# A change to a kernel

A Trainium2 kernel in raw Bass for eight cores. Each change is traced through the code before it is run; then its result is given, and at the end why.

## The inputs

From the reference program:

~~~python
kernel_name = 'mk_decoder_preln_d2_seqx_r8_25a1ff'
~~~

The reference program's inputs, by name, type and shape, before any split over the cores:

~~~text
x: float32 [16, 256, 128]
ctx_1024: float32 [16, 64, 128]
itok_BxSx64_0_2047: int32 [16, 256, 64]
mask_Bx1xSxS2_fk1: float32 [16, 1, 256, 64]
L0_attn_Wkv: float32 [128, 2048]
L0_attn_bkv: float32 [2048]
L0_attn_Wq: float32 [128, 1024]
L0_attn_bq: float32 [1024]
L0_attn_Wp: float32 [1024, 128]
L0_attn_bp: float32 [128]
L0_xattn_W_q: float32 [128, 128]
L0_xattn_W_kv_down: float32 [128, 128]
L0_xattn_W_kv_up: float32 [256, 128]
L0_xattn_W_out: float32 [128, 128]
L0_ffn_ln_scale: float32 [128]
L0_ffn_ln_bias: float32 [128]
L0_ffn_gate_w: float32 [8, 128]
L0_ffn_Wg: float32 [8, 128, 256]
L0_ffn_Wu: float32 [8, 128, 256]
L0_ffn_Wd: float32 [8, 256, 128]
L0_ffn_sWg: float32 [128, 256]
L0_ffn_sWu: float32 [128, 256]
L0_ffn_sWd: float32 [256, 128]
L1_attn_f_in_w: float32 [644, 128]
L1_attn_f_conv_w: float32 [384, 4]
L1_attn_f_conv_b: float32 [384]
L1_attn_f_dt_bias: float32 [4]
L1_attn_f_A_log: float32 [4]
L1_attn_f_Dp: float32 [4]
L1_attn_f_norm_w: float32 [256]
L1_attn_f_out_w: float32 [128, 256]
L1_attn_b_in_w: float32 [644, 128]
L1_attn_b_conv_w: float32 [384, 4]
L1_attn_b_conv_b: float32 [384]
L1_attn_b_dt_bias: float32 [4]
L1_attn_b_A_log: float32 [4]
L1_attn_b_Dp: float32 [4]
L1_attn_b_norm_w: float32 [256]
L1_attn_b_out_w: float32 [128, 256]
L1_xattn_W_q: float32 [128, 1024]
L1_xattn_W_k: float32 [128, 1024]
L1_xattn_W_v: float32 [128, 1024]
L1_xattn_W_o: float32 [1024, 128]
L1_ffn_gate_w: float32 [128, 8]
L1_ffn_gate_b: float32 [8]
L1_ffn_expert_w: float32 [8, 128, 128]
L1_ffn_expert_b: float32 [8, 128]
~~~

## The kernel

This version passes the check below. Parts that the changes do not touch are left out, as marked.

~~~python
from contextlib import ExitStack
import concourse.bass as bass
from concourse import mybir
F32 = mybir.dt.float32
F32R = mybir.dt.float32r
I32 = mybir.dt.int32
BF16 = mybir.dt.bfloat16
ALU = mybir.AluOpType
ACT = mybir.ActivationFunctionType
AX = mybir.AxisListType.X
LN_EXP = "natural_log_exp_and_others"
NCORES = 8
P = 128
BALL, S, D = 16, 256, 128
B = BALL // NCORES
U = S // P
NT = B * U
TOK = NT * P
K = 64
EPS = 1e-5
class Scope:
    def __init__(self, nc, stack, prefix, sems):
        self.nc, self.stack, self.prefix, self.sems = nc, stack, prefix, sems
    def sb(self, name, shape, dt=F32):
        return self.stack.enter_context(self.nc.sbuf_tensor(f"{self.prefix}_{name}", shape, dt))
    def ps(self, name, shape, dt=F32):
        return self.stack.enter_context(self.nc.psum_tensor(f"{self.prefix}_{name}", shape, dt))
    def sem(self, name):
        self.sems.append(self.nc.alloc_semaphore(f"{self.prefix}_{name}"))
        return self.sems[-1]
def bcast(ap, n, where):
    return ap.unsqueeze(where).to_broadcast(list(ap.shape[:where]) + [n] + list(ap.shape[where:]))
def product(pe, out, lhsT, rhs):
# ... lines 34 to 39 stand in the diff
        self.eps = m.sb("eps", [P, 1])
        self.n_counted = self.n_norms = 0
    def set_eps(self, pool):
        pool.memset(self.eps[:, :], EPS).then_inc(self.eps_ready, 1)
class Norm:
    def __init__(self, m, name, n, sems):
        self.n, self.sems = n, sems
        self.stats = m.sb(f"{name}_stats", [P, n, 6])
        self.mv = m.sb(f"{name}_mean_var", [P, n, 2])
        self.ln = m.sb(f"{name}_ln_var", [P, n])
        self.rstd = m.sb(f"{name}_rstd", [P, n])
        self.base = sems.n_counted
        sems.n_counted += 2 * n
        sems.n_norms += 1
        self.nth = sems.n_norms
    def count(self, dve, x, t):
# ... lines 56 to 60 left out
    def invert(self, act):
        if self.nth == 1:
            act.wait_ge(self.sems.eps_ready, 1)
        act.wait_ge(self.sems.counted, self.base + 2 * self.n)
        act.activation(self.ln[:, :], self.mv[:, :, 1], ACT.Ln, bias=self.sems.eps[:, 0:1]).then_inc(self.sems.inverted, 1)
        act.wait_ge(self.sems.inverted, 2 * self.nth - 1)
        act.activation(self.rstd[:, :], self.ln[:, :], ACT.Exp, scale=-0.5).then_inc(self.sems.inverted, 1)
# ... lines 68 to 71 left out
class Weights:
    def __init__(self, m, dram, groups):
        self.m, self.dram, self.groups = m, dram, groups
        self.loaded = {group: m.sem(f"{group}_loaded") for group in groups}
        self.on_chip = {n: m.sb(f"w_{n}", list(dram[n].shape), dram[n].dtype) for names in groups.values() for n in names}
    def __getitem__(self, name):
        return self.on_chip[name]
    def start(self, sp, group):
        for name in self.groups[group]:
            every = tuple(slice(None) for _ in self.dram[name].shape)
            sp.dma_start(self.on_chip[name][every], self.dram[name]).then_inc(self.loaded[group], 16)
    def wait(self, eng, group):
        eng.wait_ge(self.loaded[group], 16 * len(self.groups[group]))
def row_counter(m, w, bias):
# ... lines 86 to 135 left out
    def unpack(dve):
# ... lines 137 to 148 left out
        dve.tensor_scalar(bias[:, :, :], named, 0.0, NEVER, ALU.is_equal, ALU.mult).then_inc(counted, 1)
# ... lines 150 to 152 left out
    def finish_bias(dve):
        dve.wait_ge(logged, 1)
        dve.wait_ge(counted, 2)
        dve.tensor_tensor(bias[:, :, :], bias[:, :, :], log, ALU.add).then_inc(counted, 1)
        dve.wait_ge(counted, 3)
    return count_rows, unpack, take_logs, finish_bias
def self_attention(nc, block, stack, x, ident, w, sems, own_norm, all_norm, next_norm, bias):
    H, HD = 16, 64
    HP = H // 2
    Q = B * H
    PP = P // BALL
    NALL = S // PP
    NCH = len(all_norm)
    CT = NALL // NCH
    HT = NALL // U
    NTURN = NALL // 4
    NSTEP = HT // 2
    SCALE = 1.0 / HD**0.5
    m = Scope(nc, stack, "sa", sems)
    xall = m.sb("x_all", [P, NALL, D])
    xallT = m.sb("x_all_T", [D, NALL, P])
    xn = m.sb("xn", [P, NT, D])
    qbias = m.sb("q_bias", [D, H])
    one = m.sb("one", [1, P])
    crow = m.sb("const_row", [1, D])
    qk = m.sb("queries", [D, S // 2, B, H, 2])
    spread = m.sb("spread", [P, HT, 2, 2, BALL])
    oT = qk[:, :, :, :, :].rearrange("d s b h e -> d (s b h e)").rearrange("d (b h s) -> d b h s", b=B, h=H)
    count_rows, unpack_counts, take_logs, finish_bias = row_counter(m, w, bias)
    with ExitStack() as until_queries:
        early = Scope(nc, until_queries, "sa", sems)
        wqT, wkT = early.sb("wqT", [P, HP, D]), early.sb("wkT", [P, HP, D])
# ... lines 185 to 190 stand in the diff
    rowmax = m.sb("rowmax", [P, 2 * HT])
    rowsum = m.sb("rowsum", [P, 2 * HT])
    rinv = m.sb("rinv", [P, 2 * HT])
    HALVES = 2
    IN = HT // HALVES
    ps_o = m.ps("ps_o", [P, 4, 512])
    ps_s = [m.ps(f"ps_s{u}", [P, 512]) for u in range(2)]
    ps_x = [m.ps(f"ps_x{n}", [P, 512]) for n in range(2)]
    own_ready, own_turned, own_high, own_low = (m.sem(n) for n in ("own_ready", "own_turned", "own_high", "own_low"))
    a_mm, a_high, a_low, qbias_mm, qbias_ready = (m.sem(n) for n in ("a_mm", "a_high", "a_low", "qbias_mm", "qbias_ready"))
    crow_mm, crow_ready, q_mm, q_ready, m_mm, m_ready = (m.sem(n) for n in ("crow_mm", "crow_ready", "q_mm", "q_ready", "m_mm", "m_ready"))
# ... lines 202 to 215 stand in the diff
    def o_view(u, half, k):
        at = P * u + PP * IN * half
        return oT[:, :, :, at : at + PP * IN].rearrange("d b h (i k e) -> d k (b h) i e", k=PP // 2, e=2)[:, k, :, :, :]
    def o_bank(u, half, k):
        return psum_bank[o_banks[u][half][k]].rearrange("d (i e q) -> d q i e", e=2, q=Q)
    OWN_TILES = 5
    def normalise(eng, n, tiles, ready):
        for g in tiles:
            tile = xall[:, CT * n + g, :]
            all_norm[n].tile(eng, tile, tile, g).then_inc(ready, 1)
    @block.sync
# ... lines 227 to 234 stand in the diff
            if name not in ("own", "sa_bq"):
# ... lines 236 to 241 stand in the diff
        for n in range(NCH):
            all_norm[n].ready(pool)
# ... lines 244 to 270 stand in the diff
            if last >= OWN_TILES:
                pe.wait_ge(xn_pool, (CT - OWN_TILES) * n + last + 1 - OWN_TILES)
            if j >= 2:
                pe.wait_ge(xallT_ready, j - 1)
            else:
                pe.wait_ge(qbias_ready, 1)
# ... lines 277 to 309 stand in the diff
                    for e in range(2):
                        s2, i_all = PP // 2 * (HT * u + i) + k, HT * u + i
                        mm = pe.matmul(ps_s[u][Q * k : Q * k + Q, BALL * (2 * i + e) : BALL * (2 * i + e) + BALL],
                                       qk[:, s2, :, :, e].rearrange("d b h -> d (b h)"),
                                       xallT[:, i_all, BALL * (2 * k + e) : BALL * (2 * k + e) + BALL],
# ... lines 315 to 361 stand in the diff
                for k in range(4):
                    rows, i_u = slice(2 * BALL * k, 2 * BALL * k + 2 * BALL), IN * half + i
                    mm = pe.matmul(psum_bank[o_banks[u][half][k]][:, 2 * Q * i : 2 * Q * i + 2 * Q], xall[rows, HT * u + i_u, :],
                                   probsT[rows, u, i_u, :], start=True, stop=True)
# ... lines 366 to 371 stand in the diff
                at_bank, at = place(h)
                mm = pe.matmul(y, oT[:, b, h, P * u : P * u + P], mh[:, at_bank, at, :], start=False, stop=(n == H - 1))
            if b == B - 1:
# ... lines 375 to 380 stand in the diff
        project(0, 1)
        project(1, 0)
        project(1, 1)
    @block.scalar
    def _(act):
        act.preload_act_table_set(LN_EXP)
        own_norm.invert(act)
        act.wait_ge(own_turned, 1)
        act.activation(xnT[:, 0, :], ps_s[1][:, :], ACT.Copy).then_inc(own_high, 1)
# ... lines 390 to 456 stand in the diff
    @block.vector
    def _(dve):
        w.wait(dve, "own")
        for t in range(NT):
            own_norm.count(dve, x[:, t, :], t)
        own_norm.finish(dve)
        own_norm.ready(dve)
        for t in range(NT):
            own_norm.tile(dve, xn[:, t, :], x[:, t, :], t).then_inc(own_ready, 1)
        def statistics(n):
            dve.wait_ge(all_loaded[n], 16)
            for g in range(CT):
                all_norm[n].count(dve, xall[:, CT * n + g, :], g)
            all_norm[n].finish(dve)
        def apply(n):
            all_norm[n].ready(dve)
            normalise(dve, n, range(OWN_TILES), xn_ready)
        def split_a(n):
            dve.wait_ge(a_high, n + 1)
            dve.tensor_tensor(ah[:, 1, n, :, :], ps_o[:, n, :].rearrange("p (c d) -> p c d", d=D), ah[:, 0, n, :, :],
# ... lines 477 to 494 stand in the diff
            if u:
                dve.wait_ge(soft, 6 * u)
# ... lines 497 to 502 stand in the diff
            dve.reciprocal(rinv[:, :], rowsum[:, :]).then_inc(soft, 1)
            dve.wait_ge(soft, 6 * u + 4)
            dve.wait_ge(zeroed, 2)
            if u:
                dve.wait_ge(probsT_ready, u)
            for e in range(2):
                pick = lambda ap: ap.rearrange("p (i e) t -> p i e t", e=2)[:, :, e, :]
                dve.tensor_tensor(spread[:, :, e, e, :], pick(probs[:, :, :]),
                                  pick(bcast(rinv[:, :], BALL, 2)), ALU.mult).then_inc(soft, 1)
            dve.wait_ge(soft, 6 * u + 6)
            dve.transpose(probsT[:, u, :, :].rearrange("p i (e q) -> p i e q", e=2),
                          spread[:, :, :, :, :].rearrange("p i e f t -> p i e (f t)")).then_inc(probsT_ready, 1)
        def add(u):
            dve.wait_ge(projected, u + 1)
            some = slice(B * u, B * u + B)
            dve.tensor_tensor(x[:, some, :], x[:, some, :], psum_bank[y_bank[u]][:, 0 : B * D].rearrange("p (b d) -> p b d", b=B),
# ... lines 519 to 529 left out
class ExpertHalves:
    def __init__(self, keep, w):
        self.raw = [w["ge_wg"], w["ge_wu"]]
        _, self.experts, f = w.dram["ge_wg"].shape
# ... lines 534 to 538 left out
        self.parts = [(n, slice(e, e + 3)) for e in range(0, self.experts, 3) for n in range(2)]
# ... lines 540 to 552 left out
    def copy_high(self, act, i):
        n, some = self.parts[i]
        act.activation(self.halves[n][:, 0, some, :], self.raw[n][:, some, :], ACT.Copy).then_inc(self.high, 1)
    def subtract(self, pool, i):
        n, some = self.parts[i]
        pool.wait_ge(self.high, i + 1)
        pool.tensor_tensor(self.halves[n][:, 1, some, :], self.raw[n][:, some, :], self.halves[n][:, 0, some, :], ALU.subtract).then_inc(self.low, 1)
class CrossContext:
    H, HD = 16, 64
    HP = H // 2
    SCALE = 1.0 / HD**0.5
    def __init__(self, keep, w):
        self.w = w
        self.keyed = keep.sb("keyed", [D, B, self.H, K])
        self.valued = keep.sb("valued", [P, B, self.HP, D])
        self.mask = keep.sb("mask_scaled", [P, NT, K])
    def begin(self, m):
        self.blocks = {n: m.sb(f"{n}_blocks", [P, B, self.HP, 2, K]) for n in ("key", "value")}
# ... lines 571 to 580 left out
    def project(self, pe, which):
# ... lines 582 to 586 left out
        for c in range(self.HP):
# ... lines 588 to 591 left out
    def copy_blocks(self, act, which, half):
        act.wait_ge(self.zeroed, 2)
        act.wait_ge(self.project_mm, (2 if which == "value" else 0) + half + 1)
        for e in range(2):
            rows = slice(K * e, K * e + K)
            src = self.banks[half][rows, :].rearrange("p (c b k) -> p c b k", c=4, b=B)
            act.activation(self.blocks[which][rows, :, 4 * half : 4 * half + 4, e, :].rearrange("p b c k -> p c b k"), src,
                           ACT.Copy).then_inc(self.block_ready, 1)
    def fold(self, pe, j):
# ... lines 601 to 608 left out
        else:
            b, half = (j - 4) // 2, (j - 4) % 2
            for i in range(4):
                c = 4 * half + i
# ... lines 613 to 615 left out
    def copy_folded(self, act, j):
        act.wait_ge(self.fold_mm, j + 1)
        bank = self.banks[j % 2]
        if j < 4:
            op = act.activation(self.keyed[:, :, 4 * j : 4 * j + 4, :].rearrange("p b (c e) k -> p c b (e k)", c=2),
                                bank[:, :].rearrange("p (c b k) -> p c b k", c=2, b=B), ACT.Copy, scale=self.SCALE)
        else:
            b, half = (j - 4) // 2, (j - 4) % 2
            op = act.activation(self.valued[:, b, 4 * half : 4 * half + 4, :], bank[:, :].rearrange("p (c d) -> p c d", d=D), ACT.Copy)
        op.then_inc(self.folded, 1)
def gathered_attention(nc, block, stack, x, ident, w, sems, norm, next_norm, bias, halves, cross):
    H, HD = 16, 8
    HP, VW = H // 2, 2 * (HD + 1)
    SCALE = 1.0 / HD**0.5
    HK = H * K
# ... lines 631 to 633 left out
    keys = m.sb("keys", [P, B, H, K])
    vals = m.sb("vals", [P, B, HP, VW])
    xn = m.sb("xn", [P, B, U, D])
    xnT = m.sb("xnT", [P, B, U * P])
    qT = m.sb("qT", [P, B, U * P])
    logits = m.sb("logits", [P, 2, H, K])
    rowmax = m.sb("rowmax", [P, 2, H])
    shifted = m.sb("shifted", [P, 2, H, K])
    probs = m.sb("probs", [P, 2, HK])
    probsT = m.sb("probsT", [P, 2, HP, P])
    rinv = m.sb("rinv", [P, 2, HP, 2])
    o = m.sb("o", [P, U, D])
    oT = m.sb("oT", [P, U, P])
    ps_s = m.ps("ps_s", [P, H, K])
    ps_p = m.ps("ps_p", [P, HP, P])
    ps_m = m.ps("ps_m", [P, 512])
    ps_o = m.ps("ps_o", [P, 512])
# ... lines 651 to 653 left out
    ps_q = [ps_m[:, 0 : U * P], ps_o[:, 0 : U * P]]
    ctx_mm, ctx_ready, key_mm, key_ready = (m.sem(n) for n in ("ctx_mm", "ctx_ready", "key_mm", "key_ready"))
    val_mm, val_ready, keys_ready, ones_ready = (m.sem(n) for n in ("val_mm", "val_ready", "keys_ready", "ones_ready"))
    xn_ready, xn_turned, xnT_ready, q_mm, qT_ready = (m.sem(n) for n in ("xn_ready", "xn_turned", "xnT_ready", "q_mm", "qT_ready"))
    scored, logits_ready, max_ready, shifted_ready = (m.sem(n) for n in ("scored", "logits_ready", "max_ready", "shifted_ready"))
# ... lines 659 to 663 left out
    def _(pool):
        w.wait(pool, "ga")
        w.wait(pool, "ge")
        for h2 in range(2):
            col = vals[:, :, :, h2 * (HD + 1) + HD].rearrange("p b c -> p (b c)")
            pool.tensor_copy(col, bcast(pmask[:, h2], B * HP, 1)).then_inc(ones_ready, 1)
        cross.zero(pool)
        pool.wait_ge(key_ready, 1)
        for b in range(B):
            pool.tensor_tensor(keys[:, b, :, :], bcast(kT[:, b, :], H, 1), bcast(hmask[:, :], K, 2), ALU.mult).then_inc(keys_ready, 1)
# ... lines 674 to 677 left out
    def _(pe):
# ... lines 679 to 686 left out
        halves.gate_bias(pe, ps_o)
        def turn_x(b):
            pe.wait_ge(xn_ready, U * b + U)
            if b:
                pe.wait_ge(xnT_ready, b)
            for u in range(U):
                mm = pe.transpose(ps_p[:, 4 * b + u, :], xn[:, b, u, :], ident[:, :])
            mm.then_inc(xn_turned, 1)
        def queries(b):
            pe.wait_ge(xnT_ready, b + 1)
            if b:
                pe.wait_ge(halves.gbias_ready, 1)
            pe.matmul(ps_q[b], w["ga_qT"][:, :], xnT[:, b, :], start=True, stop=True).then_inc(q_mm, 1)
        def scores(n):
            b, u = n // U, n % U
            if n:
                pe.wait_ge(logits_ready, n)
            else:
                pe.wait_ge(val_ready, 1)
                pe.wait_ge(ones_ready, 2)
            if u == 0:
                pe.wait_ge(qT_ready, b + 1)
                pe.wait_ge(keys_ready, b + 1)
            for half in range(2):
                mm = pe.matmul(ps_s[:, 8 * half : 8 * half + 8, :], qT[:, b, P * u : P * u + P], keys[:, b, 8 * half : 8 * half + 8, :],
                               start=True, stop=True)
            mm.then_inc(scored, 1)
        def turn_probs(n):
# ... lines 715 to 717 left out
            for c in range(HP):
                mm = pe.transpose(ps_p[:, c, :], probs[:, n % 2, P * c : P * c + P], ident[:, :])
                if c % 4 == 3:
                    mm.then_inc(probs_turned, 1)
        def attend(n):
# ... lines 723 to 725 left out
            for c in range(HP):
                mm = pe.matmul(ps_o[:, VW * c : VW * c + VW], probsT[:, n % 2, c, :], vals[:, n // U, c, :], start=True, stop=True)
            mm.then_inc(attended, 1)
        def turn_o(b):
            pe.wait_ge(o_ready, U * b + U)
            if b:
                pe.wait_ge(x_out, b)
            for u in range(U):
                mm = pe.transpose(ps_m[:, P * u : P * u + P], o[:, u, :], ident[:, :])
            mm.then_inc(o_turned, 1)
        def project(b):
            pe.wait_ge(oT_ready, b + 1)
            for u in range(U):
                mm = pe.matmul(ps_m[:, 256 + P * u : 256 + P * u + P], oT[:, u, :], w["ga_outT"][:, :], start=True, stop=True)
            mm.then_inc(projected, 1)
        for b in range(B):
            turn_x(b)
            queries(b)
        scores(0)
        cross.project(pe, "value")
        scores(1)
        cross.fold(pe, 0)
        turn_probs(0)
        scores(2)
# ... lines 750 to 752 left out
        scores(3)
# ... lines 754 to 769 left out
    def _(act):
        act.wait_ge(ctx_mm, 1)
        for e in range(2):
            act.activation(cT[:, :, e, :], ps_m[:, 0 : B * K].rearrange("p (b k) -> p b k", b=B), ACT.Copy).then_inc(ctx_ready, 1)
        act.wait_ge(key_mm, 1)
        act.activation(kT[:, :, :], ps_s[:, 0:B, :], ACT.Copy).then_inc(key_ready, 1)
        norm.invert(act)
        w.wait(act, "ge")
        halves.copy_high(act, 0)
        for b in range(B):
            act.wait_ge(xn_turned, b + 1)
            act.activation(xnT[:, b, :].rearrange("p (u q) -> p u q", u=U), ps_p[:, 4 * b : 4 * b + U, :], ACT.Copy).then_inc(xnT_ready, 1)
            act.wait_ge(q_mm, b + 1)
            act.activation(qT[:, b, :], ps_q[b], ACT.Copy, scale=SCALE).then_inc(qT_ready, 1)
        for half in range(2):
            cross.copy_blocks(act, "key", half)
        halves.copy_high(act, 1)
        for half in range(2):
            cross.copy_blocks(act, "value", half)
        def exp(n):
# ... lines 790 to 792 left out
            act.activation(probs[:, n % 2, :], shifted[:, n % 2, :, :].rearrange("p h k -> p (h k)"), ACT.Exp).then_inc(exp_ready, 1)
        def copy_probs(n):
            if n >= 2:
                act.wait_ge(attended, n - 1)
            for half in range(2):
                act.wait_ge(probs_turned, 2 * n + half + 1)
                act.activation(probsT[:, n % 2, 4 * half : 4 * half + 4, :], ps_p[:, 4 * half : 4 * half + 4, :], ACT.Copy).then_inc(probsT_ready, 1)
        def copy_o(b):
            act.wait_ge(o_turned, b + 1)
            act.activation(oT[:, :, :], ps_m[:, 0:256].rearrange("p (u q) -> p u q", u=U), ACT.Copy).then_inc(oT_ready, 1)
# ... lines 803 to 816 left out
        copy_o(0)
# ... lines 818 to 822 left out
        copy_o(1)
        cross.copy_folded(act, 7)
    @block.vector
    def _(dve):
# ... lines 827 to 830 left out
        for b in range(B):
            for u in range(U):
                norm.tile(dve, xn[:, b, u, :], x[:, B * u + b, :], B * u + b).then_inc(xn_ready, 1)
        halves.copy_gate_bias(dve, ps_o)
        dve.wait_ge(val_mm, 1)
        dst = vals[:, :, :, :].rearrange("p b c (e w) -> p (b c) e w", e=2)[:, :, :, 0:HD]
        src = ps_v.rearrange("p b (c e d) -> p (b c) e d", e=2, d=HD)
        dve.tensor_tensor(dst, src, bcast(bcast(pmask[:, :], HD, 2), B * HP, 1), ALU.mult).then_inc(val_ready, 1)
        def shift(n):
            b, u = n // U, n % U
            dve.wait_ge(scored, n + 1)
# ... lines 842 to 844 left out
            dve.tensor_tensor(logits[:, n % 2, :, :], ps_s[:, :, :], bcast(bias[:, B * u + b, :], H, 1), ALU.add).then_inc(logits_ready, 1)
            dve.wait_ge(logits_ready, n + 1)
            dve.tensor_reduce(rowmax[:, n % 2, :], logits[:, n % 2, :, :], AX, ALU.max).then_inc(max_ready, 1)
            dve.wait_ge(max_ready, n + 1)
            dve.tensor_tensor(shifted[:, n % 2, :, :], logits[:, n % 2, :, :], bcast(rowmax[:, n % 2, :], K, 2),
                              ALU.subtract).then_inc(shifted_ready, 1)
        def divide(n):
            u = n % U
            dve.wait_ge(attended, n + 1)
            if n >= U:
                dve.wait_ge(o_turned, n // U)
            out = ps_o[:, 0 : HP * VW].rearrange("p (c e w) -> p c e w", c=HP, e=2)
            dve.reciprocal(rinv[:, n % 2, :, :], out[:, :, :, HD]).then_inc(rinv_ready, 1)
            dve.wait_ge(rinv_ready, n + 1)
            dve.tensor_tensor(o[:, u, :].rearrange("p (c e d) -> p c e d", c=HP, e=2), out[:, :, :, 0:HD],
                              bcast(rinv[:, n % 2, :, :], HD, 3), ALU.mult).then_inc(o_ready, 1)
        def add(b):
            dve.wait_ge(projected, b + 1)
            view = x[:, :, :].rearrange("p (u b) d -> p u b d", u=U)[:, :, b, :]
            dve.tensor_tensor(view, view, ps_m[:, 256:512].rearrange("p (u d) -> p u d", u=U), ALU.add).then_inc(x_out, 1)
            dve.wait_ge(x_out, b + 1)
            for u in range(U):
# ... lines 867 to 877 left out
def gated_experts(nc, block, stack, x, ident, w, sems, norm, next_norm, halves):
# ... lines 879 to 887 left out
    xnT = m.sb("xnT", [D, TOK])
# ... lines 889 to 897 left out
    xn_ready, xn_turned = m.sem("xn_ready"), m.sem("xn_turned")
# ... lines 899 to 902 left out
    def _(pe):
# ... lines 904 to 906 left out
        mm.then_inc(xn_turned, 1)
        pe.wait_ge(xnT_ready, 1)
        for t in range(NT):
            mm = pe.matmul(ps_l[:, E * t : E * t + E], xnT[:, P * t : P * t + P], gateS[:, :], start=True, stop=True)
        mm.then_inc(logits_mm, 1)
        pe.wait_ge(xT_low, 1)
        def up(e, c):
# ... lines 914 to 916 left out
            for raw, bank in zip((wgs, wus), ps_u[c]):
                product(pe, bank[:, :], lambda half: raw[:, half, e, P * c : P * c + P], lambda half: xT[:, half, :]).then_inc(up_mm, 1)
# ... lines 919 to 934 left out
    def _(act):
        norm.invert(act)
# ... lines 937 to 940 left out
        act.wait_ge(xn_turned, 1)
        act.activation(xnT[:, :], ps_u[0][0][:, :], ACT.Copy).then_inc(xnT_ready, 1)
        act.activation(xT[:, 0, :], ps_u[0][0][:, :], ACT.Copy).then_inc(xT_high, 1)
# ... lines 944 to 953 left out
    def _(dve):
# ... lines 955 to 965 left out
        dve.tensor_tensor(xT[:, 1, :], xnT[:, :], xT[:, 0, :], ALU.subtract).then_inc(xT_low, 1)
# ... lines 967 to 1042 left out
INNER, STATE, TAPS, HEADS = 256, 64, 4, 4
HEADDIM = INNER // HEADS
CONV = INNER + 2 * STATE
def state_space(nc, block, stack, x, ident, w, sems, norm, next_norm):
# ... lines 1047 to 1053 left out
    xnT = m.sb("xnT", [D, TOK])
    pad = m.sb("padded", [P, DIRS, CH, B, S + TAPS - 1])
    acc = m.sb("convolved", [P, DIRS, CH, B, S])
    xs = m.sb("xs", [P, DIRS, CH, B, S])
# ... lines 1058 to 1060 left out
    sc = m.sb("scores", [P, DIRS, NT, P])
# ... lines 1062 to 1083 left out
    padded, xn_ready, xn_turned, xnT_ready = (m.sem(n) for n in ("padded", "xn_ready", "xn_turned", "xnT_ready"))
# ... lines 1085 to 1098 left out
    hole = lambda d: S if d else 0
# ... lines 1100 to 1104 left out
    def tile(v, q):
        d, b = v // B, v % B
        return d, U * b + (1 - q if d else q)
    @block.gpsimd
    def _(pool):
# ... lines 1110 to 1134 left out
    def _(pe):
# ... lines 1136 to 1139 left out
        mm.then_inc(xn_turned, 1)
        pe.wait_ge(xnT_ready, 1)
        def project(d):
            win = w[f"{dirs[d]}_in"]
            for c in range(CH):
# ... lines 1145 to 1147 left out
                pe.matmul(ps_in[c][:, :], win[:, INNER + P * c : INNER + P * c + P], xnT[:, :], start=True, stop=True).then_inc(in_mm, 1)
            for g in range(NT):
                if d and g % 2 == 0:
                    pe.wait_ge(z_ready, 2 * (d - 1) + g // 2 + 1)
                mm = pe.matmul(ps_z[g // 2][:, INNER * (g % 2) : INNER * (g % 2) + INNER], xnT[:, P * g : P * g + P], win[:, 0:INNER], start=True, stop=True)
                if g % 2:
                    mm.then_inc(z_mm, 1)
        def project_dt():
            for g in range(NT):
                mm = pe.matmul(ps_dt[:, DIRS * HEADS * g : DIRS * HEADS * (g + 1)], xnT[:, P * g : P * g + P], w["ss_dt_in"][:, :], start=True, stop=True)
# ... lines 1158 to 1163 left out
        def turn_features(d, g):
# ... lines 1165 to 1167 left out
            for c in range(CH):
                mm = pe.transpose(ps_turned[d][g % 2][:, P * c : P * c + P], xs[:, d, c, g // U, P * (g % U) : P * (g % U) + P], ident[:, :])
# ... lines 1170 to 1267 left out
    def _(act):
        norm.invert(act)
        act.wait_ge(xn_turned, 1)
        act.activation(xnT[:, :], banks[7][:, :], ACT.Copy).then_inc(xnT_ready, 1)
# ... lines 1272 to 1276 left out
        act.activation(small[:, 4, :, :, :], small[:, 3, :, :, :], ACT.Ln, bias=1.0).then_inc(a_sem, 1)
        act.preload_act_table(ACT.Silu)
        act.wait_ge(padded, DIRS)
        def copy_projections(d):
            for c in range(CH):
                act.wait_ge(in_mm, CH * d + c + 1)
                act.activation(pad[:, d, c, :, first(d) : first(d) + S], ps_in[c][:, :].rearrange("p (b s) -> p b s", b=B), ACT.Copy).then_inc(in_ready, 1)
                act.activation(acc[:, d, c, :, :], ps_in[c][:, :].rearrange("p (b s) -> p b s", b=B), ACT.Identity,
                               scale=conv_w(d)[:, c, TAPS - 1 : TAPS], bias=conv_b(d)[:, c : c + 1]).then_inc(own_tap, 1)
# ... lines 1286 to 1291 left out
        def copy_c(d):
            act.wait_ge(c_mm, d + 1)
            act.activation(cs[:, d, :], ps_c[:, :], ACT.Copy).then_inc(c_ready, 1)
        def copy_turned(d, g):
            act.wait_ge(turned_in, NT * d + g + 1)
            act.activation(xb[:, d, g, :], ps_turned[d][g % 2][:, 0 : INNER + STATE], ACT.Copy).then_inc(xb_ready, 1)
# ... lines 1298 to 1319 left out
        def copy_state(v):
# ... lines 1321 to 1323 left out
            act.activation(st[:, :], ps_s[0:STATE, 0:INNER], ACT.Copy).then_inc(state_ready, 1)
        def square(v, q):
# ... lines 1326 to 1332 left out
            act.activation(yT[:, q, :, :], ps_t[q][:, 0:INNER].rearrange("p (c j) -> p c j", c=2), ACT.Copy).then_inc(yT_ready, 1)
        def copy_out(v, q):
            d, g = tile(v, q)
            act.wait_ge(out_mm, 2 * v + q + 1)
            act.activation(y_out[:, d, g, :], ps_t[q][:, INNER : INNER + D], ACT.Copy).then_inc(out_ready, 1)
# ... lines 1338 to 1364 left out
    def _(dve):
# ... lines 1366 to 1371 left out
        def convolve(d):
            for c in range(CH):
                dve.wait_ge(in_ready, CH * d + c + 1)
                dve.wait_ge(own_tap, CH * d + c + 1)
                for n in range(TAPS - 1):
                    at = TAPS - 1 - n if d else n
# ... lines 1378 to 1477 left out
class ThresholdExperts:
# ... lines 1479 to 1481 left out
    def __init__(self, m, x, ident, w, norms, small, large):
# ... lines 1483 to 1487 left out
        self.xnT = m.sb("te_xnT", [D, NT, P])
# ... lines 1489 to 1493 left out
        self.xn_ready, self.xn_turned, self.xnT_ready = (m.sem(f"te_{n}") for n in ("xn_ready", "xn_turned", "xnT_ready"))
# ... lines 1495 to 1499 left out
    def some(self, g):
        return slice(self.G * g, self.G * g + self.G)
    def store(self, sp, out_dram, stored):
        for t in range(NT):
            sp.wait_ge(self.x_out, t + 1)
            sp.dma_start(out_dram[:, t, :], self.x[:, t, :]).then_inc(stored, 16)
        sp.wait_ge(stored, 16 * NT)
    def turn(self, pe, g):
# ... lines 1508 to 1510 left out
        mm.then_inc(self.xn_turned, 1)
# ... lines 1512 to 1532 left out
    def invert(self, act, g):
        self.norms[g].invert(act)
    def copy_turned(self, act, g):
        act.wait_ge(self.xn_turned, g + 1)
        act.activation(self.xnT[:, self.some(g), :], self.ps_t[g][:, 0 : self.G * P].rearrange("p (t q) -> p t q", q=P), ACT.Copy).then_inc(self.xnT_ready, 1)
    def exp(self, act, g):
        act.wait_ge(self.gated, self.STEPS * g + 3)
        act.activation(self.gt[:, 2, self.some(g), :], self.gt[:, 1, self.some(g), :], ACT.Exp).then_inc(self.gate_exp, 1)
    def copy_weights(self, act, g):
        act.wait_ge(self.turned, g + 1)
        act.activation(self.wT[:, self.some(g), :], self.ps_l[g][0 : self.E, P : P + self.G * P].rearrange("p (t q) -> p t q", q=P), ACT.Copy).then_inc(self.wT_ready, 1)
    def statistics(self, dve, g):
        self.norms[g].finish(dve)
# ... lines 1546 to 1549 left out
    def gate(self, dve, g):
# ... lines 1551 to 1575 left out
        dve.tensor_tensor(self.weight[:, self.some(g), :], gt(4), bcast(gs(5), E, 2), ALU.mult).then_inc(gated, 1)
# ... lines 1577 to 1598 left out
def cross_attention(nc, block, stack, x, ident, w, sems, norm, next_norms, cross, out_dram, stored):
    H, HP = cross.H, cross.HP
    m = Scope(nc, stack, "xa", sems)
    xn = m.sb("xn", [P, NT, D])
    xnT = m.sb("xnT", [D, NT, P])
    rowmax = m.sb("rowmax", [P, 2, H])
    shifted = m.sb("shifted", [P, 2, H, K])
    probs = m.sb("probs", [P, 2, H, K])
    rowsum = m.sb("rowsum", [P, 2, H])
    rinv = m.sb("rinv", [P, 2, H])
    normed = m.sb("normed", [P, 2, H * K])
    probsT = m.sb("probsT", [P, HP, P])
# ... lines 1611 to 1614 left out
    xn_ready, xn_turned, xnT_ready = (m.sem(n) for n in ("xn_ready", "xn_turned", "xnT_ready"))
    scored, max_ready, shifted_ready = (m.sem(n) for n in ("scored", "max_ready", "shifted_ready"))
# ... lines 1617 to 1630 left out
    def _(pool):
# ... lines 1632 to 1634 left out
    def _(pe):
# ... lines 1636 to 1640 left out
        def scores(n):
            for half in range(2):
                mm = pe.matmul(ps_s[n % 2][:, 8 * half : 8 * half + 8, :], xnT[:, n, :], cross.keyed[:, n % B, 8 * half : 8 * half + 8, :],
                               start=False, stop=True)
            mm.then_inc(scored, 1)
# ... lines 1646 to 1665 left out
        mm.then_inc(xn_turned, 1)
# ... lines 1667 to 1689 left out
    def _(act):
        norm.invert(act)
        act.wait_ge(xn_turned, 1)
        act.activation(xnT[:, :, :], ps_y[0][:, :].rearrange("p (t q) -> p t q", t=NT), ACT.Copy).then_inc(xnT_ready, 1)
        def exp(n):
# ... lines 1695 to 1697 left out
            act.activation(probs[:, n % 2, :, :], shifted[:, n % 2, :, :], ACT.Exp).then_inc(exp_ready, 1)
        def copy_probs(n):
            if n:
                act.wait_ge(attended, n)
            for half in range(2):
                act.wait_ge(probs_turned, 2 * n + half + 1)
                act.activation(probsT[:, 4 * half : 4 * half + 4, :], ps_a[half], ACT.Copy).then_inc(probsT_ready, 1)
# ... lines 1705 to 1720 left out
    def _(dve):
# ... lines 1722 to 1725 left out
        def shift(n):
            i = n % 2
            dve.wait_ge(scored, n + 1)
            if n >= 2:
                dve.wait_ge(exp_ready, n - 1)
            dve.tensor_reduce(rowmax[:, i, :], ps_s[i][:, :, :], AX, ALU.max).then_inc(max_ready, 1)
            dve.wait_ge(max_ready, n + 1)
            dve.tensor_tensor(shifted[:, i, :, :], ps_s[i][:, :, :], bcast(rowmax[:, i, :], K, 2), ALU.subtract).then_inc(shifted_ready, 1)
        def invert(n):
            i = n % 2
            dve.wait_ge(exp_ready, n + 1)
            if n >= 2:
                dve.wait_ge(rinv_ready, n - 1)
                dve.wait_ge(normed_ready, n - 1)
            dve.tensor_reduce(rowsum[:, i, :], probs[:, i, :, :], AX, ALU.add).then_inc(summed, 1)
            dve.wait_ge(summed, n + 1)
            dve.reciprocal(rinv[:, i, :], rowsum[:, i, :]).then_inc(rinv_ready, 1)
# ... lines 1743 to 1773 left out
    def _(sp):
# ... lines 1775 to 1787 left out
def decoder(nc, dram, out_dram):
    sems = []
    with ExitStack() as stack:
# ... lines 1791 to 1796 left out
        all_norm = [Norm(m, f"all{n}", S * BALL // P // 4, norm_sems) for n in range(4)]
# ... lines 1798 to 1808 left out
        bias = m.sb("row_bias", [P, NT, K])
# ... lines 1810 to 1820 left out
def kernel(**inp):
# ... lines 1822 to 1878 left out
    dram = {n: nc.dram_tensor(f"in_{n}", v.shape, mybir.dt.from_np(v.dtype), kind="ExternalInput").ap() for n, v in maps[0].items()}
# ... lines 1880 to 1884 left out
~~~

## The check

Each version is built for the chip and then run in the instruction-level simulator with its race detector on. The run must end, and the outputs must be finite and agree with the reference within bounds. A version can fail by a data race, a semaphore race, a deadlock, NaN or inf, wrong values, a read of memory that it has not written, or a refusal by the build. The simulator fills memory that was never written with NaN and refuses most reads of bytes that still belong to an earlier tile.

## Change 1, to the kernel above

~~~diff
--- before.py
+++ after.py
@@ -34,6 +34,9 @@
     for n, (a, b) in enumerate(((0, 1), (1, 0), (0, 0))):
         mm = pe.matmul(out, lhsT(a), rhs(b), start=(n == 0), stop=(n == 2))
     return mm
+def keep_busy(pe, out, operand, n):
+    for _ in range(n):
+        pe.matmul(out, operand, operand, start=True, stop=True)
 class NormSems:
     def __init__(self, m):
         self.counted, self.inverted, self.eps_ready = m.sem("counted"), m.sem("inverted"), m.sem("eps_ready")
@@ -185,6 +188,7 @@
         xnT = early.sb("xnT", [D, 2, NT * P], F32R)
         ah = early.sb("a_halves", [D, 2, 4, 4, D], F32R)
     mh = m.sb("m_heads", [D, 4, 4, D])
+    idle = m.sb("idle_operand", [P, P])
     probsT = m.sb("probsT", [P, U, HT, 2 * Q])
     shifted = m.sb("shifted", [P, 2 * HT, BALL])
     probs = m.sb("probs", [P, 2 * HT, BALL])
@@ -202,14 +206,18 @@
     xn_ready, xn_pool, xn_turned, xallT_ready, zeroed = (m.sem(n) for n in ("xn_ready", "xn_pool", "xn_turned", "xallT_ready", "zeroed"))
     scored, soft, exp_ready, probsT_ready = (m.sem(n) for n in ("scored", "soft", "exp_ready", "probsT_ready"))
     attended, o_copied, projected, x_out = (m.sem(n) for n in ("attended", "o_copied", "projected", "x_out"))
-    qk_loaded = m.sem("qk_loaded")
+    qk_loaded, idle_ready, xallT_late = m.sem("qk_loaded"), m.sem("idle_ready"), m.sem("xallT_late")
     all_loaded = [m.sem(f"x_all_loaded{n}") for n in range(NCH)]
     psum_bank = [ps_o[:, n, :] for n in range(4)] + [ps_s[0][:, :], ps_s[1][:, :], ps_x[0][:, :], ps_x[1][:, :]]
     o_banks = [[(0, 1, 2, 3), (6, 7, 4, 0)], [(2, 3, 4, 5), (6, 7, 0, 2)]]
     y_bank = [1, 3]
-    q_banks = [[4, 5, 4, 5] + [0, 1, 4, 5] * 3, [0, 1, 5, 2] * 4]
+    Q_BANKS = ((4, 5, 0, 1), (0, 1, 2))
+    M_BANKS = (3, 5)
+    CROW_BANK = 3
     def q_bank(u, n):
-        return psum_bank[q_banks[u][n]]
+        return psum_bank[Q_BANKS[u][n % len(Q_BANKS[u])]]
+    def m_bank(n):
+        return psum_bank[M_BANKS[n % 2]]
     def place(h):
         return 2 * (h // 2 // 4) + h % 2, h // 2 % 4
     heads = sorted(range(H), key=place)
@@ -227,8 +235,9 @@
     def _(sp):
         w.start(sp, "own")
         w.start(sp, "sa_bq")
-        sp.dma_start(wqT[:, :, :], w.dram["sa_wqT"]).then_inc(qk_loaded, 16)
-        sp.dma_start(wkT[:, :, :], w.dram["sa_wkT"]).then_inc(qk_loaded, 16)
+        for half in (slice(0, HP // 2), slice(HP // 2, HP)):
+            sp.dma_start(wqT[:, half, :], w.dram["sa_wqT"][:, half, :]).then_inc(qk_loaded, 16)
+            sp.dma_start(wkT[:, half, :], w.dram["sa_wkT"][:, half, :]).then_inc(qk_loaded, 16)
         for n in range(NCH):
             sp.dma_start(xall[:, CT * n : CT * n + CT, :], w.dram["x_all"][:, CT * n : CT * n + CT, :]).then_inc(all_loaded[n], 16)
         for name in w.groups:
@@ -236,6 +245,7 @@
                 w.start(sp, name)
     @block.gpsimd
     def _(pool):
+        pool.memset(idle[:, :], 0.0).then_inc(idle_ready, 1)
         own_norm.sems.set_eps(pool)
         pool.memset(one[:, :], 1.0).then_inc(zeroed, 1)
         pool.memset(spread[:, :, :, :, :], 0.0).then_inc(zeroed, 1)
@@ -244,27 +254,31 @@
             normalise(pool, n, range(OWN_TILES, CT), xn_pool)
     @block.tensor
     def _(pe):
+        pe.wait_ge(idle_ready, 1)
+        keep_busy(pe, ps_x[1][:, 0:P], idle[:, :], 14)
         w.wait(pe, "own")
         pe.wait_ge(own_ready, NT)
         for t in range(NT):
             mm = pe.transpose(ps_s[1][:, P * t : P * t + P], xn[:, t, :], ident[:, :])
         mm.then_inc(own_turned, 1)
+        keep_busy(pe, ps_x[1][:, 0:P], idle[:, :], 4)
         w.wait(pe, "sa_bq")
         bq = w["sa_bq"]
-        pe.wait_ge(qk_loaded, 32)
         def fold_queries(n):
             for h in heads[4 * n : 4 * n + 4]:
                 r, c = HD * (h % 2), h // 2
                 bank, at = place(h)
                 mm = pe.matmul(ps_o[:, bank, P * at : P * at + P], wqT[r : r + HD, c, :], wkT[r : r + HD, c, :], start=True, stop=True)
             mm.then_inc(a_mm, 1)
+        pe.wait_ge(qk_loaded, 32)
         fold_queries(0)
         fold_queries(1)
+        pe.wait_ge(qk_loaded, 64)
+        fold_queries(2)
+        fold_queries(3)
         for c in range(HP):
             mm = pe.matmul(ps_x[0][:, 2 * c : 2 * c + 2], wkT[:, c, :], bq[:, c, :], start=True, stop=True)
         mm.then_inc(qbias_mm, 1)
-        fold_queries(2)
-        fold_queries(3)
         def turn(j):
             n, last = 4 * j // CT, (4 * j + 3) % CT
             pe.wait_ge(xn_ready, OWN_TILES * n + min(OWN_TILES, last + 1))
@@ -277,33 +291,41 @@
             for g in range(4):
                 mm = pe.transpose(ps_x[j % 2][:, P * g : P * g + P], xall[:, 4 * j + g, :], ident[:, :])
             mm.then_inc(xn_turned, 1)
-        def queries(u, n):
-            at_bank, at = place(heads[n])
-            pe.wait_ge(a_low, 4 if u else max(at_bank + 1, 2 if n >= 4 else 1))
-            if u:
-                pe.wait_ge(q_ready, H + n - 3 if n >= 4 else H)
-            elif n >= 2:
-                pe.wait_ge(q_ready, n - 1 if n < 8 else n - 3)
-            product(pe, q_bank(u, n)[:, 0 : B * P], lambda half: ah[:, half, at_bank, at, :],
-                    lambda half: xnT[:, half, B * P * u : B * P * u + B * P]).then_inc(q_mm, 1)
+        def queries(u, some):
+            for n in some:
+                at_bank, at = place(heads[n])
+                back = len(Q_BANKS[u])
+                pe.wait_ge(a_low, at_bank + 1 if u == 0 else 4)
+                if u == 0 and n in (2, 3):
+                    pe.wait_ge(a_low, n - 1)
+                elif n >= back:
+                    pe.wait_ge(q_ready, H * u + n - back + 1)
+                elif u:
+                    pe.wait_ge(q_ready, H)
+                product(pe, q_bank(u, n)[:, 0 : B * P], lambda half: ah[:, half, at_bank, at, :],
+                        lambda half: xnT[:, half, B * P * u : B * P * u + B * P]).then_inc(q_mm, 1)
         wvT, wp, bv, bp = w["sa_wvT"], w["sa_wp"], w["sa_bv"], w["sa_bp"]
         def fold_values(n):
             if n == 0:
                 w.wait(pe, "sa_vp")
+                pe.wait_ge(a_low, 4)
+            if n == 1:
+                pe.wait_ge(q_ready, H)
             if n >= 2:
                 pe.wait_ge(m_ready, n - 1)
             for i in range(4 * n, 4 * n + 4):
                 h = heads[i]
                 r, c = HD * (h % 2), h // 2
                 at_bank, at = place(h)
-                mm = pe.matmul(ps_o[:, 3 * (n % 2), P * at : P * at + P], wvT[r : r + HD, c, :], wp[r : r + HD, c, :], start=True, stop=True)
+                mm = pe.matmul(m_bank(n)[:, P * at : P * at + P], wvT[r : r + HD, c, :], wp[r : r + HD, c, :], start=True, stop=True)
             mm.then_inc(m_mm, 1)
         def fold_bias():
             pe.wait_ge(zeroed, 1)
-            pe.wait_ge(xallT_ready, NTURN)
+            pe.wait_ge(o_copied, 4)
+            row = psum_bank[CROW_BANK][0:1, 0:D]
             for c in range(HP):
-                pe.matmul(ps_x[0][0:1, 0:D], bv[:, c : c + 1], wp[:, c, :], start=(c == 0), stop=False)
-            pe.matmul(ps_x[0][0:1, 0:D], one[:, 0:1], bp[:, :], start=False, stop=True).then_inc(crow_mm, 1)
+                pe.matmul(row, bv[:, c : c + 1], wp[:, c, :], start=(c == 0), stop=False)
+            pe.matmul(row, one[:, 0:1], bp[:, :], start=False, stop=True).then_inc(crow_mm, 1)
         def scores(u, some):
             for i in some:
                 for k in range(4):
@@ -315,47 +337,42 @@
                                        start=True, stop=True, skip_group_check=True)
             return mm
         pe.wait_ge(own_low, 1)
-        for n in range(8):
-            queries(0, n)
+        queries(0, range(8))
         turn(0)
         turn(1)
-        for n in range(8, H):
-            queries(0, n)
+        queries(0, range(8, H))
         turn(2)
         turn(3)
-        for n in range(4):
-            queries(1, n)
-        pe.wait_ge(xallT_ready, 2)
-        for n in range(4, 8):
-            queries(1, n)
-            scores(0, [2 * n - 8, 2 * n - 7])
+        queries(1, range(3))
+        fold_values(0)
+        fold_values(1)
+        pe.wait_ge(xallT_ready, 4)
+        scores(0, range(4))
+        for n in range(3):
+            queries(1, [3 + n])
+            mm = scores(0, range(4 * n + 4, 4 * n + 8))
+        mm.then_inc(scored, 1)
         turn(4)
         turn(5)
-        pe.wait_ge(xallT_ready, 4)
-        for n in range(8, H):
-            queries(1, n)
-            mm = scores(0, [n])
-        mm.then_inc(scored, 1)
+        queries(1, range(6, 9))
         turn(6)
         turn(7)
+        queries(1, range(9, 12))
+        fold_values(2)
+        queries(1, range(12, 14))
+        fold_values(3)
+        queries(1, range(14, H))
         pe.wait_ge(q_ready, U * H)
-        fold_values(0)
-        pe.wait_ge(xallT_ready, 6)
-        scores(1, range(4))
-        fold_values(1)
-        scores(1, range(4, 8))
-        fold_values(2)
-        pe.wait_ge(xallT_ready, NTURN)
-        scores(1, range(8, 12))
-        fold_values(3)
-        scores(1, range(12, HT)).then_inc(scored, 1)
-        fold_bias()
+        pe.wait_ge(m_ready, 4)
+        pe.wait_ge(xallT_ready, NTURN - 2)
+        pe.wait_ge(xallT_late, 2)
+        scores(1, range(HT)).then_inc(scored, 1)
         def attend(u, half):
             if half == 0:
                 pe.wait_ge(probsT_ready, u + 1)
-                if u == 0:
-                    pe.wait_ge(m_ready, 4)
+                if u:
                     pe.wait_ge(crow_ready, 1)
+                    pe.wait_ge(o_copied, 7)
             else:
                 pe.wait_ge(o_copied, 8 * u + 1)
             for i in range(IN):
@@ -366,6 +383,7 @@
             mm.then_inc(attended, 1)
         def project(u, b):
             pe.wait_ge(o_copied, 2 * 4 * (u + 1))
+            pe.wait_ge(crow_ready, 1)
             y = psum_bank[y_bank[u]][:, D * b : D * b + D]
             pe.matmul(y, one[:, :], crow[:, :], start=True, stop=False)
             for n, h in enumerate(heads):
@@ -375,6 +393,7 @@
                 mm.then_inc(projected, 1)
         attend(0, 0)
         attend(0, 1)
+        fold_bias()
         project(0, 0)
         attend(1, 0)
         attend(1, 1)
@@ -390,67 +409,53 @@
         def copy_a(n):
             act.wait_ge(a_mm, n + 1)
             act.activation(ah[:, 0, n, :, :], ps_o[:, n, :].rearrange("p (c d) -> p c d", d=D), ACT.Copy).then_inc(a_high, 1)
-        copy_a(0)
-        copy_a(1)
+        for n in range(4):
+            copy_a(n)
+        all_norm[0].invert(act)
         act.wait_ge(qbias_mm, 1)
         act.activation(qbias[:, :], ps_x[0][:, 0:H], ACT.Copy).then_inc(qbias_ready, 1)
-        copy_a(2)
-        copy_a(3)
         act.wait_ge(qbias_ready, 1)
-        all_norm[0].invert(act)
-        def copy_queries(u, n):
-            h = heads[n]
-            act.wait_ge(q_mm, H * u + n + 1)
-            act.activation(qk[:, S // 4 * u : S // 4 * u + S // 4, :, h, :].rearrange("d s b e -> d b s e"),
-                           q_bank(u, n)[:, 0 : B * P].rearrange("d (b s e) -> d b s e", b=B, e=2),
-                           ACT.Identity, bias=qbias[:, h : h + 1]).then_inc(q_ready, 1)
+        def copy_queries(u, some):
+            for n in some:
+                h = heads[n]
+                act.wait_ge(q_mm, H * u + n + 1)
+                act.activation(qk[:, S // 4 * u : S // 4 * u + S // 4, :, h, :].rearrange("d s b e -> d b s e"),
+                               q_bank(u, n)[:, 0 : B * P].rearrange("d (b s e) -> d b s e", b=B, e=2),
+                               ACT.Identity, bias=qbias[:, h : h + 1]).then_inc(q_ready, 1)
         def copy_turned(j):
             act.wait_ge(xn_turned, j + 1)
             act.activation(xallT[:, 4 * j : 4 * j + 4, :], ps_x[j % 2][:, :].rearrange("p (i t) -> p i t", t=P),
                            ACT.Copy).then_inc(xallT_ready, 1)
-        def copy_values(n):
-            act.wait_ge(m_mm, n + 1)
-            act.activation(mh[:, n, :, :], ps_o[:, 3 * (n % 2), :].rearrange("p (c d) -> p c d", d=D), ACT.Copy).then_inc(m_ready, 1)
         def soften(u):
             act.wait_ge(soft, 6 * u + 2)
             act.activation(probs[:, :, :], shifted[:, :, :], ACT.Exp, scale=SCALE).then_inc(exp_ready, 1)
-        for n in range(8):
-            copy_queries(0, n)
+        copy_queries(0, range(6))
+        all_norm[1].invert(act)
+        copy_queries(0, range(6, 8))
         copy_turned(0)
         copy_turned(1)
-        for n in range(8, 12):
-            copy_queries(0, n)
-        all_norm[1].invert(act)
-        for n in range(12, H):
-            copy_queries(0, n)
+        copy_queries(0, range(8, 10))
+        all_norm[2].invert(act)
+        copy_queries(0, range(10, 15))
+        all_norm[3].invert(act)
+        copy_queries(0, range(15, H))
         copy_turned(2)
         copy_turned(3)
-        for n in range(4):
-            copy_queries(1, n)
-        all_norm[2].invert(act)
-        for n in range(4, 8):
-            copy_queries(1, n)
+        copy_queries(1, range(6))
         copy_turned(4)
         copy_turned(5)
-        for n in range(8, 12):
-            copy_queries(1, n)
-        all_norm[3].invert(act)
-        for n in range(12, H):
-            copy_queries(1, n)
-        copy_turned(6)
-        copy_turned(7)
+        copy_queries(1, range(6, 8))
         soften(0)
-        for n in range(4):
-            copy_values(n)
-        act.wait_ge(crow_mm, 1)
-        act.activation(crow[:, :], ps_x[0][0:1, 0:D], ACT.Copy).then_inc(crow_ready, 1)
+        copy_queries(1, range(8, H))
         def copy_o(u, half):
             act.wait_ge(attended, 2 * u + half + 1)
             for k in range(4):
                 act.activation(o_view(u, half, k), o_bank(u, half, k), ACT.Copy).then_inc(o_copied, 1)
+        copy_o(0, 0)
         soften(1)
-        copy_o(0, 0)
         copy_o(0, 1)
+        act.wait_ge(crow_mm, 1)
+        act.activation(crow[:, :], psum_bank[CROW_BANK][0:1, 0:D], ACT.Copy).then_inc(crow_ready, 1)
         copy_o(1, 0)
         copy_o(1, 1)
         take_logs(act)
@@ -477,18 +482,28 @@
                               ALU.subtract).then_inc(a_low, 1)
         dve.wait_ge(own_high, 1)
         dve.tensor_tensor(xnT[:, 1, :], ps_s[1][:, :], xnT[:, 0, :], ALU.subtract).then_inc(own_low, 1)
-        statistics(0)
+        def copy_values(n):
+            dve.wait_ge(m_mm, n + 1)
+            dve.tensor_copy(mh[:, n, :, :], m_bank(n).rearrange("p (c d) -> p c d", d=D)).then_inc(m_ready, 1)
+        def copy_turned(j):
+            dve.wait_ge(xn_turned, j + 1)
+            dve.tensor_copy(xallT[:, 4 * j : 4 * j + 4, :], ps_x[j % 2][:, :].rearrange("p (i t) -> p i t", t=P)).then_inc(xallT_late, 1)
         split_a(0)
         split_a(1)
+        statistics(0)
+        split_a(2)
+        split_a(3)
         apply(0)
         statistics(1)
-        split_a(2)
-        split_a(3)
+        statistics(2)
         apply(1)
-        statistics(2)
+        statistics(3)
         apply(2)
-        statistics(3)
+        copy_values(0)
+        copy_values(1)
         apply(3)
+        copy_turned(NTURN - 2)
+        copy_turned(NTURN - 1)
         def softmax(u):
             dve.wait_ge(scored, u + 1)
             logits = ps_s[u][:, :].rearrange("p (g t) -> p g t", t=BALL)
@@ -497,6 +512,9 @@
             dve.tensor_reduce(rowmax[:, :], logits, AX, ALU.max).then_inc(soft, 1)
             dve.wait_ge(soft, 6 * u + 1)
             dve.tensor_tensor(shifted[:, :, :], logits, bcast(rowmax[:, :], BALL, 2), ALU.subtract).then_inc(soft, 1)
+            if u == 0:
+                copy_values(2)
+                copy_values(3)
             dve.wait_ge(exp_ready, u + 1)
             dve.tensor_reduce(rowsum[:, :], probs[:, :, :], AX, ALU.add).then_inc(soft, 1)
             dve.wait_ge(soft, 6 * u + 3)
~~~

### Trace

1. The diff in order.
- `keep_busy`: fp32 matmuls whose result nothing uses.
- `idle`, [P, P] fp32, is allocated between `mh` and `probsT`.
- `idle_ready` and `xallT_late` are added. Query banks become (4,5,0,1) and (0,1,2), fold banks (3,5), crow bank 3.
- SP: four half loads of `wqT`/`wkT`, all incrementing `qk_loaded`.
- Pool: memset of `idle`.
- PE: 14 matmuls into bank 7 at the start, 4 more after `own_turned`; waits of 32 and 64 on `qk_loaded`; new orders for queries, turns, value folds, scores and crow.
- ACT: new copy order.
- DVE: takes over the `mh` copies and the last two `xallT` turns; split, statistics and apply are reordered.

2. Constants: PP=8, NALL=32, HT=16, CT=8, NTURN=8, H=16, Q=32. Banks 0-3 are `ps_o`, 4-5 `ps_s`, 6-7 `ps_x`.

3. Do the `qk_loaded` waits identify their loads? Heads 0-7 have c = h//2 in 0..3, so folds 0 and 1 need only the first halves. But four DMAs of 16 each share the semaphore, and PE waits for 32. SP starts all four with no wait between them. The Trainium skill's page on DMA bandwidth and descriptors says that completion is not FIFO per issuing engine, and that DMAs in flight on one semaphore can fill each other's count. The second-half loads can therefore help to meet the 32 while a first half is still landing. The wait for 64 is sound. This is a genuine weakness, and it stays open.

4. Are the query banks free? For u=0, n=0,1 use banks 4 and 5 after `own_low`. n=2 uses bank 0 after a_low 1, n=3 uses bank 1 after a_low 2. n=4 reuses bank 4 at q_ready 1, n=15 reuses bank 1 at q_ready 12. For u=1, n=0..2 need q_ready 16 and a_low 4, n=3 needs 17, n=15 needs 29. `fold_values(0)` takes bank 3 after a_low 4. `fold_values(1)` takes bank 5 after q_ready 16. Folds 2 and 3 need m_ready 1 and 2. The banks close.

5. Can the new order deadlock? `turn(7)` needs xallT_ready 6, supplied by ACT copies 0-5. DVE's `copy_turned(6)` and `(7)` need xn_turned 7 and 8. PE reaches those turns after queries(1,6..8), whose largest need is q_ready 22, and ACT's `copy_queries(1, range(6))` supplies it. ACT then copies 6 and 7 (q_ready 24) and enters `soften(0)`, needing soft 2. DVE raises soft 2 before `copy_values(2)`. PE n=11 needs q_ready 25, which is ACT's copy of n=8, after `soften(0)`. `fold_values(2)` follows, then DVE continues. No cycle appears.

6. Attention banks: `attend(0,0)` uses 0-3 after q_ready 32 and m_ready 4. `attend(0,1)` uses 6,7,4,0 after o_copied 1; the late turns and softmax(0) are finished by then. `fold_bias` takes bank 3 after o_copied 4. `attend(1,0)` waits for crow_ready and o_copied 7, so banks 3 and 4 are drained. These close too.

7. Who owns the bytes of the buffers placed after `early`? `wqT`, `wkT`, `xnT` and `ah` belong to the `until_queries` stack. The block ends before `mh = m.sb(...)`, so those buffers are released at allocation time and later allocations can take their bytes. With the region's start as 0, in bytes per partition:
- `wqT` 8·128·4 = 4096: 0-4096. `wkT`: 4096-8192.
- `xnT` 2·512·4 = 4096: 8192-12288.
- `ah` 2·4·4·128·4 = 16384: 12288-28672.
- `mh` 8192: 0-8192. `idle` 512: 8192-8704.
- `probsT` 2·16·64·4 = 8192: 8704-16896.
- `shifted` 32·16·4 = 2048: 16896-18944. `probs`: 18944-20992.
These offsets assume that the released region is reused from its start, as the nested stack indicates.

8. `idle` then lies on `xnT[:, 0, 0:128]`. PE raises `own_turned` on its last own transpose, then issues `keep_busy(..., 4)`, which reads `idle`. ACT waits only for `own_turned` before `act.activation(xnT[:, 0, :], ...)`. Nothing puts those four reads before that write. The first 14 matmuls are earlier on PE and are covered; the last four are not. This is a write against reads with no order.

9. Does the softmax scratch still wait until the queries are done? In the earlier order the `scored` increment came after every `queries(1, n)`, so DVE could not write `shifted` or `probsT` while `ah` and `xnT` were needed. Now `mm.then_inc(scored, 1)` follows only queries(1,5). DVE also passes the late turns, which puts it after queries(1,8), and then writes `shifted` in softmax(0).
`ah` half 0 has bank 2 at 16384-18432 and bank 3 at 18432-20480. `shifted` at 16896-18944 covers most of bank 2 and the first slot of bank 3. Queries n=9,10,11 read bank 2 and n=12 reads bank 3 slot 0.
No wait in `queries` delays DVE's write until those reads are finished: n=9 and n=10 can run beside it.

10. For n=11 the situation is stronger. Its q_ready 25 comes after `soften(0)`, which waits for `shifted` to be written. Its weights have therefore been overwritten before it starts. ACT's `probs` write at 18944-20992 likewise lands on bank 3 (n=13..15) and the start of half 1. `probsT[:,0]` at 8704-12800 covers much of `xnT`, again with no wait for queries n=14 and n=15 in softmax(0).

11. `mh` over `wqT`/`wkT`: the first DVE write needs m_mm 1, raised after the a folds and the bias matmuls on PE. That pair closes. `idle` itself is written before its first read through `idle_ready`, and its matmul operands are fp32 in SBUF, which is legal.

12. Ranking: the shared count of step 3 is a possible early semaphore fault. The `idle`/`xnT` access meets PE's trailing reads before PE even reaches the wait for 32, and the `shifted`/`ah` overlap exists on every schedule. Wrong queries would follow, but unordered accesses to the same SBUF bytes come earlier. The forecast is a data race, with the semaphore race as the main alternative.

Verdict before the run: it fails with a data race (chance of passing: 5 in 100).

### Result

The version read memory that it had not written, or went out of bounds.

~~~text
RuntimeError: Attempt to read data for sbuf tensor sa_idle_operand (id: 125) accessed memory that's potentially conflicting with
  - sa_xnT (line 25, 
~~~

## Trying a fix

Step 8 found it: the cut message names `sa_idle_operand` over `sa_xnT`. `idle` and the softmax scratch of steps 9 and 10 need bytes outside `early`; `probsT` can instead wait for `q_ready` 32, which costs less space. Step 3's halves need separate semaphores.

~~~diff
--- before.py
+++ after.py
@@ -181,4 +181,10 @@
     qk = m.sb("queries", [D, S // 2, B, H, 2])
     spread = m.sb("spread", [P, HT, 2, 2, BALL])
+    idle = m.sb("idle_operand", [P, P])
+    shifted = m.sb("shifted", [P, 2 * HT, BALL])
+    probs = m.sb("probs", [P, 2 * HT, BALL])
+    rowmax = m.sb("rowmax", [P, 2 * HT])
+    rowsum = m.sb("rowsum", [P, 2 * HT])
+    rinv = m.sb("rinv", [P, 2 * HT])
     oT = qk[:, :, :, :, :].rearrange("d s b h e -> d (s b h e)").rearrange("d (b h s) -> d b h s", b=B, h=H)
     count_rows, unpack_counts, take_logs, finish_bias = row_counter(m, w, bias)
@@ -189,11 +195,5 @@
         ah = early.sb("a_halves", [D, 2, 4, 4, D], F32R)
     mh = m.sb("m_heads", [D, 4, 4, D])
-    idle = m.sb("idle_operand", [P, P])
     probsT = m.sb("probsT", [P, U, HT, 2 * Q])
-    shifted = m.sb("shifted", [P, 2 * HT, BALL])
-    probs = m.sb("probs", [P, 2 * HT, BALL])
-    rowmax = m.sb("rowmax", [P, 2 * HT])
-    rowsum = m.sb("rowsum", [P, 2 * HT])
-    rinv = m.sb("rinv", [P, 2 * HT])
     HALVES = 2
     IN = HT // HALVES
@@ -208,4 +208,5 @@
     attended, o_copied, projected, x_out = (m.sem(n) for n in ("attended", "o_copied", "projected", "x_out"))
     qk_loaded, idle_ready, xallT_late = m.sem("qk_loaded"), m.sem("idle_ready"), m.sem("xallT_late")
+    qk_late = m.sem("qk_late")
     all_loaded = [m.sem(f"x_all_loaded{n}") for n in range(NCH)]
     psum_bank = [ps_o[:, n, :] for n in range(4)] + [ps_s[0][:, :], ps_s[1][:, :], ps_x[0][:, :], ps_x[1][:, :]]
@@ -236,7 +237,7 @@
         w.start(sp, "own")
         w.start(sp, "sa_bq")
-        for half in (slice(0, HP // 2), slice(HP // 2, HP)):
-            sp.dma_start(wqT[:, half, :], w.dram["sa_wqT"][:, half, :]).then_inc(qk_loaded, 16)
-            sp.dma_start(wkT[:, half, :], w.dram["sa_wkT"][:, half, :]).then_inc(qk_loaded, 16)
+        for half, loaded in ((slice(0, HP // 2), qk_loaded), (slice(HP // 2, HP), qk_late)):
+            sp.dma_start(wqT[:, half, :], w.dram["sa_wqT"][:, half, :]).then_inc(loaded, 16)
+            sp.dma_start(wkT[:, half, :], w.dram["sa_wkT"][:, half, :]).then_inc(loaded, 16)
         for n in range(NCH):
             sp.dma_start(xall[:, CT * n : CT * n + CT, :], w.dram["x_all"][:, CT * n : CT * n + CT, :]).then_inc(all_loaded[n], 16)
@@ -274,5 +275,5 @@
         fold_queries(0)
         fold_queries(1)
-        pe.wait_ge(qk_loaded, 64)
+        pe.wait_ge(qk_late, 32)
         fold_queries(2)
         fold_queries(3)
@@ -529,4 +530,5 @@
                                   pick(bcast(rinv[:, :], BALL, 2)), ALU.mult).then_inc(soft, 1)
             dve.wait_ge(soft, 6 * u + 6)
+            dve.wait_ge(q_ready, U * H)
             dve.transpose(probsT[:, u, :, :].rearrange("p i (e q) -> p i e q", e=2),
                           spread[:, :, :, :, :].rearrange("p i e f t -> p i e (f t)")).then_inc(probsT_ready, 1)
~~~

`idle`, `shifted`, `probs` and the row buffers no longer share bytes with `xnT` or `ah`, while `mh` still covers only `wqT` and `wkT`. `q_ready` 32 puts the last query reads before `probsT`, and those queries need nothing from the transpose, so no cycle arises. The peak within `self_attention` grows by 4992 bytes per partition and one semaphore; the left-out allocations make that space the main risk, with a second hidden race next. Chance of passing: 77 in 100.

The patched version passed the check.

The pass confirms that the patched version has no fault the check finds. No run tested the move of the scratch, the `q_ready` wait or the semaphore split alone, and it was not run on a chip. The patch cures the fault. It gives up the overlap of the first `probsT` transpose with the last queries. Allocating `probsT` before `until_queries` as well would keep that overlap, for 8192 more bytes.

## Why change 1 failed

The deciding rule comes from the stated check: most reads of bytes that still belong to an earlier tile are refused. `xnT` is the earlier allocation here, and `idle` takes its released bytes. The first 14 matmuls on `idle` come before `own_turned`, so only the last four can read it after ACT has written `xnT[:, 0, :]`.

Before the change no `idle` existed. The increment of `scored` followed every `queries(1, n)`, so DVE reached the softmax scratch only after PE had issued the last reads of `xnT` and `ah`.

For the reported pair only the checker objects. The product of `idle` goes to bank 7 and is never used, and the memset precedes every write of `xnT`. The softmax buffers on live operands would corrupt queries on a chip (not run).

The trace in hindsight. Step 8 found the exact bytes and the exact reads, and they are unordered as it says. The false step is 12, which forecast a data race from them. It did not ask what the checker does at a read of `idle` once its bytes carry `xnT`'s name.

Steps 9 and 10 hold: `shifted` at 16896-18944 lies over slots 1 to 3 of bank 2 of half 0 of `ah` and slot 0 of bank 3, and n=11 needs q_ready 25, which comes after `soften(0)`. In the patched version `shifted` and `probs` have bytes of their own, and `probsT` still shares bytes but is written after q_ready 32. Step 3's shared `qk_loaded` count is also gone: each half has its own semaphore and a wait for 32. Neither fault is named in the printed message.

To carry over. When a change allocates a buffer after a nested allocation stack has closed, compare its last reads, as well as its first, with every write to the buffer that held those bytes. A read that can meet the other name's bytes should be forecast as the checker's ownership refusal as well as a data race.
